# A change to a kernel

A Trainium2 kernel in raw Bass. Each change is traced through the code before it is run; then its result is given, and at the end why.

## The inputs

From the reference program:

~~~python
kernel_name = 'mk_audio_tower_d1_tok_audfeat256_r4_8ae835'
~~~

The reference program's inputs, by name, type and shape:

~~~text
x: float32 [64, 64, 256]
L0_tok_w: float32 [1, 64]
L0_tok_b: float32 [1]
L0_attn_wq: float32 [1024, 64]
L0_attn_wkv: float32 [128, 64]
L0_attn_wo: float32 [64, 1024]
L0_attn_q_norm_w: float32 [64]
L0_attn_k_norm_w: float32 [64]
L0_ffn_router_w: float32 [8, 64]
L0_ffn_w1: float32 [8, 64, 64]
L0_ffn_b1: float32 [8, 64]
L0_ffn_w2: float32 [8, 64, 64]
L0_ffn_b2: float32 [8, 64]
~~~

## The kernel

This version passes the check below. Parts that the changes do not touch are left out, as marked.

~~~python
from contextlib import ExitStack
import numpy as np
import concourse.bass as bass
from concourse import mybir
F32 = mybir.dt.float32
F32R = mybir.dt.float32r
I32 = mybir.dt.int32
ALU = mybir.AluOpType
ACT = mybir.ActivationFunctionType
AX = mybir.AxisListType.X
B, F, TIME, K = 64, 64, 256, 8
W = TIME // K
D = F
H = 16
E = 8
P = 128
NPAIR = H // 2
HALVES = 2
RB = B // HALVES
NT = RB * W // P
TOK = NT * P
NJ = B // 2 // HALVES
EPS_LN = 1e-5
EPS_RMS = 1.1920929e-07
# ... lines 25 to 30 stand in the diff
    [0, P, D, D, W, 32, (E // 2) * P, NPAIR * 32, E]).tolist()
def shape_constants():
    c = np.zeros((P, C_END), np.float32)
# ... lines 34 to 36 left out
    theta = np.arange(W, dtype=np.float32)[:, None] * freqs[None, :].astype(np.float32)
    cos, sin = np.cos(theta).astype(np.float32), np.sin(theta).astype(np.float32)
    c[:, C_COS:C_SIN] = np.repeat(cos, 2, axis=1)[p % W]
    c[:, C_SIN:C_MASK] = (np.repeat(sin, 2, axis=1) * np.tile([-1.0, 1.0], D // 2))[p % W]
    c[:, C_MASK:C_ROW] = np.where(np.arange(W)[None, :] <= (p % W)[:, None], 0.0, NEG)
    q = np.arange(32)
    c[:, C_ROW:C_SELC] = (p[:, None] % 64) == (32 * (q // 16) + q % 16)[None, :]
    for pr in range(E // 2):
# ... lines 45 to 48 left out
        for h2 in range(2):
# ... lines 50 to 52 left out
    for h2 in range(2):
# ... lines 54 to 58 left out
def pe_order():
    jobs = []
    def add(region, *key):
        jobs.append((key, region))
    turn = [0]
    def add01(*key):
        add("P%d" % (turn[0] % 2), *key)
        turn[0] += 1
    def attention(hf, extra, between={}):
        for T in range(NT + 4):
            if T < NT:
                add01("S", hf, T)
            if 3 <= T < NT + 3:
# ... lines 72 to 78 stand in the diff
    def one(region, *key):
        return lambda: add(region, *key)
    add("B5", "score", 0)
    add("P2", "wb", 0, 0)
    add("P0", "wb", 0, 1)
    add("B4", "hT", 0)
    add("P2", "wb", 0, 2)
    add("B5", "xT", 0)
    add("P2", "wb", 0, 3)
    turn[0] = 1
    add01("A", 0, 0, 0)
# ... lines 90 to 96 left out
    add("B4", "kv", 1)
    add("B5", "score", 1)
    add01("A", 0, 1, 2)
    add01("A", 0, 1, 3)
    for k in range(8):
        add01("D", 0, k)
        if k == 0:
            add("B5", "ss", 0)
        if k in (1, 3, 5, 7):
            add("P2", "wb", 1, k // 2)
        if k == 4:
# ... lines 108 to 115 stand in the diff
    for q in range(4):
        add01("A", 1, 1, q)
        if q == 0:
            add("B4", "yT", 1)
    add("P2", "KT", 1)
    for k in range(8):
        add01("D", 1, k)
        if k == 0:
            add("B5", "ss", 1)
        if k == 4:
            add("B4", "ssT", 1)
# ... lines 127 to 155 stand in the diff
def audio_tower(nc, x, tok_w_t, tok_b, wq_t, wkv_t, wo_t, q_norm_w, k_norm_w, router_t, w1_t, b1_t, w2, b2,
                const, rot, out):
    jobs = pe_order()
    region_of, use_of, uses = {}, {}, {}
    for key, region in jobs:
        uses[region] = uses.get(region, 0) + 1
        region_of[key], use_of[key] = region, uses[region]
    with ExitStack() as ctx:
        def sb(name, shape, dt=F32):
            return ctx.enter_context(nc.sbuf_tensor(name, shape, dt))
        def sem(name):
            return ctx.enter_context(nc.semaphore(name))
        ps = {r: ctx.enter_context(nc.psum_tensor("ps_" + r, [P, 1024], F32)) for r in ("P0", "P1", "P2")}
        ps |= {r: ctx.enter_context(nc.psum_tensor("ps_" + r, [P, 512], F32)) for r in ("B4", "B5")}
        filled = {r: sem("filled_" + r) for r in ps}
        freed = {r: sem("freed_" + r) for r in ps}
        qr_sb = sb("qr_sb", [P, RB, NPAIR, W])
        raw = qr_sb[:, :, :, :].rearrange("p b a t -> p (b a t)")
        wq_raw, wkv_raw, w1_raw, router_raw = (raw[:, a:b] for a, b in ((0, 1024), (1024, 1152), (1152, 1664), (1664, 1672)))
# ... lines 175 to 180 left out
        norm_w = sb("norm_w", [P, 2, D])
        key_gain = sb("key_gain", [P, D])
        tokb_sb = sb("tokb_sb", [P, 1])
        wz = sb("wz", [P, 64])
        wqT = sb("wqT", [P, 2, H * D], F32R)
        wkvT = sb("wkvT", [P, 2, P], F32R)
        routerT = sb("routerT", [P, 2, E], F32R)
        w1s = sb("w1s", [P, 2, E * D], F32R)
# ... lines 189 to 196 left out
        prod = sb("prod", [P, 2, 4 * TIME])
        pooledT = sb("pooledT", [P, NJ * W])
        after_x = x_sb[:, :, :].rearrange("p j t -> p (j t)")
        value_block = after_x[:, 0:RB * P].rearrange("p (b m) -> p b m", b=RB)
# ... lines 201 to 213 left out
        kv_sb = sb("kv_sb", [P, NT, P])
# ... lines 215 to 223 left out
        xs2 = xs
        rt = sb("rt", [P, 8, NT, E])
        r1 = sb("r1", [P, 6, NT])
        gate = sb("gate", [P, HALVES * NT, 2 * E], F32R)
        hid = rot_sb[:, :, :].rearrange("p t m -> p (t m)").rearrange("p (r n) -> p r n", r=E // 2)
        z_sb = y_sb
# ... lines 230 to 236 stand in the diff
        block = ctx.enter_context(nc.Block())
        def wait_filled(eng, *key):
            r = region_of[key]
            eng.wait_ge(filled[r], use_of[key])
            return ps[r]
        def is_freed(*key):
            return freed[region_of[key]]
        def wait_freed(eng, *key):
            eng.wait_ge(freed[region_of[key]], use_of[key])
        def rotated(k):
            return qr_sb[:, :, :, 4 * k:4 * k + 4].rearrange("p b a t -> p t a b")
        def square_slot_free(eng, hf, p):
            if p >= SQ_RING:
                eng.wait_ge(S["squares_used"], (NPAIR - 1) * hf + p - SQ_RING + 1)
            elif hf:
                wait_filled(eng, "PT", 0, NT - 1)
# ... lines 253 to 262 stand in the diff
                    sp.dma_start(x_sb[:, j:j + 8, :], xv[:, j:j + 8, :]).then_inc(s_x[hf][g], 16)
            sp.dma_start(w1_raw[0:64, :], w1_t).then_inc(s_wff, 16)
            sp.dma_start(w1_raw[64:128, :], w1_t).then_inc(s_wff, 16)
            sp.dma_start(rot_sb[:, :, :], rot.rearrange("p (t m) -> p t m", t=W)).then_inc(s_rot, 16)
            sp.dma_start(w2_sb[:, :, :], w2.rearrange("(a e) f m -> (e f) a m", e=2)).then_inc(s_wff, 16)
            sp.dma_start(b1_sb[:, :], b1_t).then_inc(s_wff, 16)
            sp.dma_start(woT[:, :, :], wo_t.rearrange("p (a m) -> p a m", a=NPAIR)).then_inc(s_wo, 16)
            sp.wait_ge(S["zeroed"], 1)
            sp.dma_start(b2_sb[0:E, :], b2).then_inc(s_wff, 16)
            sp.dma_start(b2_sb[E:2 * E, :], b2).then_inc(s_wff, 16)
            ov = out.rearrange("(J j c) w f -> c j w J f", c=2, j=4)
            n = 0
            for s, (t0, nt) in enumerate(SEG):
                wait_freed(sp, "zT", s)
                r = h2_sb[:, t0:t0 + nt, :].rearrange("p (J c) f -> p c J f", c=2)
                for c in range(2):
                    for j4 in range(4):
                        sp.dma_start(ov[c, j4, :, t0 // 2:(t0 + nt) // 2, :],
                                     r[32 * j4:32 * j4 + 32, c, :, :]).then_inc(s_out, 16)
                        n += 16
            sp.wait_ge(s_out, n)
        @block.gpsimd
        def _(pool):
            def rows(n):
                return prob[:, n % PROB_RING, :, :, :, :].rearrange("p g j h s -> p (g j h) s")
            def scale(hf, T):
# ... lines 289 to 292 left out
                nc.gpsimd.tensor_tensor(rows(n), rows(n), r.unsqueeze(2).to_broadcast([P, 16, W]),
                                        ALU.mult).then_inc(S["logits_ready"], 1)
            def normalise(hf, T):
                n = NT * hf + T
                pool.wait_ge(S["prob_sums"], n + 1)
                nc.gpsimd.tensor_tensor(rows(n), rows(n), row_stat[:, n % PROB_RING, 2, :].unsqueeze(2).to_broadcast([P, 16, W]),
                                        ALU.mult).then_inc(S["prob_ready"], 1)
            nc.gpsimd.memset(wz[:, :], 0.0).then_inc(S["wz_zero"], 1)
            nc.gpsimd.memset(b2_sb[:, :], 0.0).then_inc(S["zeroed"], 1)
            def squares(hf, p):
                wait_freed(pool, "A", hf, 0, p // 2)
                square_slot_free(pool, hf, p)
                nc.gpsimd.tensor_tensor(sq_sb[:, p % SQ_RING, 0:512], q_sb[:, p, 0:512], q_sb[:, p, 0:512],
                                        ALU.mult).then_inc(S["q_squared_p"], 1)
            steps = [0]
            def link(ins):
                steps[0] += 1
                ins.then_inc(S["pool_link"], 1)
                pool.wait_ge(S["pool_link"], steps[0])
            def rope(hf):
                wait_freed(pool, "kv", 2 * hf)
                wait_freed(pool, "kv", 2 * hf + 1)
                mul = nc.gpsimd.tensor_tensor
                k, b = kv_sb[:, :, 0:D], key_tmp[:, :, :]
                cos, sin = (cst[:, o:o + D].unsqueeze(1).to_broadcast([P, NT, D]) for o in (C_COS, C_SIN))
                kp, bp, sp_ = (a.rearrange("p n (i c) -> p n i c", c=2) for a in (k, b, sin))
                for c in range(2):
                    link(mul(bp[:, :, :, c], kp[:, :, :, 1 - c], sp_[:, :, :, c], ALU.mult))
# ... lines 321 to 335 stand in the diff
                    for p in range(NPAIR):
                        squares(hf, p)
                for T in range(NT + 1):
                    if T < NT:
                        scale(hf, T)
                    if T >= 1:
# ... lines 342 to 351 stand in the diff
                act.dma_start(wq_raw[r, :], wq_t).then_inc(s_wq, 16)
                act.dma_start(wkv_raw[r, :], wkv_t).then_inc(s_wsm, 16)
                act.dma_start(router_raw[r, :], router_t).then_inc(s_wsm, 16)
            act.dma_start(norm_w[:, 0, :], q_norm_w.rearrange("(a d) -> a d", a=1).to_broadcast([P, D])).then_inc(s_wsm, 16)
            act.dma_start(norm_w[:, 1, :], k_norm_w.rearrange("(a d) -> a d", a=1).to_broadcast([P, D])).then_inc(s_wsm, 16)
            def copy(o, i):
# ... lines 358 to 363 stand in the diff
                nc.scalar.activation(pool_w[r, :], score_sb[r, :], ACT.Exp).then_inc(S["pool_exp"], 1)
            def h_out(q):
                t = wait_filled(act, "hT", q)
                copy(h_sb[:, 4 * q:4 * q + 4, :], t[:, 0:256].rearrange("p (n f) -> p n f", f=D)).then_inc(is_freed("hT", q), 1)
            def xs_hi(q):
                t = wait_filled(act, "xT", q)
                if q >= 2:
                    wait_filled(act, "A", 0, 1, 3)
                    wait_filled(act, "kv", 1)
                copy(xs[:, 512 * (q % 2):512 * (q % 2) + 512], t[:, :]).then_inc(S["xs_hi"], 1)
# ... lines 374 to 380 stand in the diff
                t = wait_filled(act, "KT", hf)
                act.wait_ge(S["zeroed"], 3)
                if hf:
                    wait_filled(act, "S", 0, NT - 1)
                for h2 in range(2):
                    r = slice(64 * h2, 64 * h2 + 64)
                    i = copy(key_block[r, 0:RB, W * h2:W * h2 + W], t[r, :].rearrange("p (b s) -> p b s", s=W))
                i.then_inc(is_freed("KT", hf), 1)
            def q_out(hf, c, q):
                t = wait_filled(act, "A", hf, c, q)
                if hf and q == 0:
                    wait_filled(act, "OP", c)
                copy(q_sb[:, 2 * q:2 * q + 2, 512 * c:512 * c + 512], t[:, :].rearrange("p (a n) -> p a n", a=2))\
                    .then_inc(is_freed("A", hf, c, q), 1)
            def q_square(hf, p):
                wait_freed(act, "A", hf, 1, p // 2)
                square_slot_free(act, hf, p)
                nc.scalar.activation(sq_sb[:, p % SQ_RING, 512:1024], q_sb[:, p, 512:1024],
                                     ACT.Square).then_inc(S["q_squared"], 1)
            def qr_out(hf, k):
                t = wait_filled(act, "D", hf, k)
# ... lines 402 to 410 stand in the diff
                    wait_filled(act, "PV", 0, NT - 1)
# ... lines 412 to 421 stand in the diff
                act.wait_ge(S["logits_ready"], n + 1)
                e = prob[:, n % PROB_RING, :, :, :, :].rearrange("p g j h s -> p (g j h s)")
                nc.scalar.activation(e, e, ACT.Exp).then_inc(S["prob_exp"], 1)
            def attended_out(hf, T):
                t = wait_filled(act, "PV", hf, T)
                if T == 0:
                    wait_filled(act, "D", hf, 7)
                copy(o_sb[:, :, P * T:P * T + P].rearrange("p a (j t) -> p j a t", j=4),
                     t[:, :].rearrange("p (j a t) -> p j a t", j=4, a=NPAIR)).then_inc(is_freed("PV", hf, T), 1)
# ... lines 431 to 434 left out
            def attn(hf, extra):
                for T in range(NT + 4):
                    if 3 <= T < NT + 3:
                        probT_out(hf, T - 3)
                    if T >= 4:
                        attended_out(hf, T - 4)
                    if T < NT:
                        exp_out(hf, T)
                    for f in extra.get(T, []):
                        f()
            def y_out(q):
                t = wait_filled(act, "OP", q)
                if q == 2:
                    wait_filled(act, "zT", 0)
                o = 256 * (q % 2)
                copy(y_sb[:, o:o + 256], t[:, 0:256]).then_inc(is_freed("OP", q), 1)
            def xs2_hi(s):
                t0, nt = SEG[s]
                t = wait_filled(act, "x2T", s)
                if s == 0:
                    wait_filled(act, "A", 1, 1, 3)
                    wait_filled(act, "kv", 3)
                elif s == 1:
                    wait_filled(act, "L1", 0, 3)
                    wait_filled(act, "lg", 0)
                copy(xs2[:, P * (t0 % NT):P * (t0 % NT + nt)], t[:, 0:P * nt]).then_inc(S["xs2_hi"], 1)
            def gate_exp(s):
                nt = SEG[s][1]
                wait_freed(act, "lg", s)
                nc.scalar.activation(rt[:, 0, 0:nt, :], rt[:, 0, 0:nt, :], ACT.Exp).then_inc(S["gate_exp"], 1)
            def gateT_out(s):
                t0, nt = SEG[s]
                t = wait_filled(act, "cT", s)
                if s:
                    wait_filled(act, "L2", 0)
                act.wait_ge(S["zeroed"], 4)
                copy(gateT[0:2 * E, P * (t0 % NT):P * (t0 % NT + nt)], t[0:2 * E, 0:P * nt]).then_inc(is_freed("cT", s), 1)
            def gelu(s):
                t0, nt = SEG[s]
                if s == 0:
                    act.wait_ge(s_wff, 96)
                wait_filled(act, *(("L2", 0) if s else ("D", 1, 7)))
                for i in range(nt // 2):
                    t = wait_filled(act, "L1", s, i)
                    n = 8 // nt
                    for a in range(n):
                        pr = n * i + a
                        ins = nc.scalar.activation(hid[:, pr, P * (t0 % NT):P * (t0 % NT + nt)],
                                                   t[:, P * nt * a:P * nt * (a + 1)], ACT.Gelu, bias=b1_sb[:, pr:pr + 1])
                    ins.then_inc(is_freed("L1", s, i), 1)
            def z_out(s):
                n = 64 * SEG[s][1]
                o = 256 * (s == 2)
                t = wait_filled(act, "L2", s)
# ... lines 489 to 504 stand in the diff
            q_out(0, 0, 0)
            h_out(1)
            for q in range(1, 4):
                q_out(0, 0, q)
            xs_hi(1)
            q_out(0, 1, 0)
            q_out(0, 1, 1)
            kv_out(0)
            kv_out(1)
# ... lines 514 to 547 stand in the diff
            xs2_hi(2)
            gate_exp(2)
            gelu(2)
            z_out(1)
            gateT_out(2)
            z_out(2)
        @block.vector
        def _(dve):
            chain = [0]
            def link(ins):
                chain[0] += 1
                ins.then_inc(S["dve_link"], 1)
                dve.wait_ge(S["dve_link"], chain[0])
            tt, ts, red, stt = (nc.vector.tensor_tensor, nc.vector.tensor_scalar, nc.vector.tensor_reduce,
# ... lines 562 to 564 left out
            def rsqrt(y, v, t):
                link(ts(t.bitcast(I32), v.bitcast(I32), 1, None, ALU.logical_shift_right))
                link(ts(y.bitcast(I32), t.bitcast(I32), -1.0, float(RSQRT_MAGIC), ALU.mult, ALU.add))
                for step in range(3):
                    link(tt(t, y, y, ALU.mult))
                    link(stt(out=t, in0=t, scalar=-0.5, in1=v, op0=ALU.mult, op1=ALU.mult))
                    last = stt(out=y, in0=t, scalar=1.5, in1=y, op0=ALU.add, op1=ALU.mult)
                    if step < 2:
                        link(last)
                return last
            dve.wait_ge(s_cst, 16)
# ... lines 576 to 595 stand in the diff
                sc, pw = score_sb[r, :], pool_w[r, :]
                mx, sm, inv = (win_stat[r, i, :] for i in range(3))
                dve.wait_ge(s_tokw, 48)
                ts(sc, t[r, 0:TIME], tokb_sb[r, :], None, ALU.add).then_inc(is_freed("score", hf), 1)
                wait_freed(dve, "score", hf)
                v = sc.rearrange("p (w k) -> p w k", k=K)
                link(red(mx, v, AX, ALU.max))
                tt(v, v, bc(mx, K), ALU.subtract).then_inc(S["score_shift"], 1)
                dve.wait_ge(S["pool_exp"], hf + 1)
                v = pw.rearrange("p (w k) -> p w k", k=K)
                link(red(sm, v, AX, ALU.add))
                link(nc.vector.reciprocal(inv, sm))
                link(tt(v, v, bc(inv, K), ALU.mult))
                other = slice(64 - 64 * hf, 128 - 64 * hf)
                link(nc.vector.tensor_copy(pool_ws[r, hf, :], pw))
                tt(pool_ws[other, hf, :], pw, pool_ws[r, hf, :].bitcast(F32), ALU.subtract)\
                    .then_inc(S["pool_w_ready"], 1)
            def pool_sum(hf, i):
                n = 4 * hf + i
# ... lines 615 to 627 stand in the diff
                link(red(sm, h, AX, ALU.add))
                link(ts(nm, sm, 1.0 / D, None, ALU.mult))
                link(tt(dev, h, bc(nm, D), ALU.subtract))
                link(tt(sqd, dev, dev, ALU.mult))
                link(red(ss, sqd, AX, ALU.add))
                link(ts(v, ss, 1.0 / D, EPS_LN, ALU.mult, ALU.add))
                link(rsqrt(y, v, t))
                d2 = dev.unsqueeze(2).to_broadcast([P, nt, 2, D])
                y2 = y.unsqueeze(2).unsqueeze(3).to_broadcast([P, nt, 2, D])
                return tt(o, d2, y2, ALU.mult)
            def ln1(q, nq):
                for i in range(q, q + nq):
                    wait_freed(dve, "hT", i)
                if q == 2:
                    wait_filled(dve, "xT", 1)
                c = 4 * (q % 2)
                layernorm(ln_sb[:, c:c + 4 * nq, :, :], h_sb[:, 4 * q:4 * (q + nq), :], 4 * nq).then_inc(S["ln_ready"], nq)
            def xs_lo(q):
                t = wait_filled(dve, "xT", q)
                dve.wait_ge(S["xs_hi"], q + 1)
# ... lines 648 to 655 stand in the diff
                link(ts(v, ss, 1.0 / D, EPS_RMS, ALU.mult, ALU.add))
                link(rsqrt(y, v, t))
                a = ktmp[:, 0, :, :]
                link(tt(a, kv_sb[:, :, 0:D], bc(y, D), ALU.mult))
                if hf:
                    wait_filled(dve, "KT", 0)
                g = key_gain[:, :].unsqueeze(1).unsqueeze(1).to_broadcast([P, NT, 2, D])
                tt(kn[:, :, :, :], a.unsqueeze(2).to_broadcast([P, NT, 2, D]), g, ALU.mult)\
# ... lines 664 to 681 left out
            def shift(hf, T):
# ... lines 683 to 690 left out
                tt(e16, sv, m, ALU.add).then_inc(is_freed("S", hf, T), 1)
# ... lines 692 to 695 left out
                tt(e, e, bc(mx, W), ALU.subtract).then_inc(S["scores_shifted"], 1)
# ... lines 697 to 703 left out
            def attn(hf, extra):
                for T in range(NT + 1):
                    if T < NT:
                        shift(hf, T)
                    if T >= 1:
                        sums(hf, T - 1)
                    for f in extra.get(T, []):
                        f()
            def ln2(s):
                t0, nt = SEG[s]
                for q in range(t0 // 4, (t0 + nt) // 4):
                    t = wait_filled(dve, "yT", q)
                    tv = t[:, 0:256].rearrange("p (i c m) -> p c i m", c=2, m=D)
                    h, h2 = (b[:, 4 * q:4 * q + 4, :].rearrange("p (c i) m -> p c i m", c=2) for b in (h_sb, h2_sb))
                    tt(h2, tv, h, ALU.add).then_inc(is_freed("yT", q), 1)
                    wait_freed(dve, "yT", q)
                h2 = h2_sb[:, t0:t0 + nt, :]
                wait_filled(dve, *(("x2T", 0) if s else ("xT", 3)))
                o = ln2_sb[:, t0 % NT:t0 % NT + nt, :, :]
                layernorm(o, h2, nt).then_inc(S["ln2_ready"], 1)
                dve.wait_ge(S["ln2_ready"], s + 1)
                link(tt(h2, h2, o[:, :, 0, :], ALU.add))
            def xs2_lo(s):
                t0, nt = SEG[s]
                t = wait_filled(dve, "x2T", s)
                dve.wait_ge(S["xs2_hi"], s + 1)
                o = xs2[64:128, P * (t0 % NT):P * (t0 % NT + nt)]
                tt(o, t[64:128, 0:P * nt], o.bitcast(F32), ALU.subtract).then_inc(is_freed("x2T", s), 1)
            def router(s):
# ... lines 733 to 737 left out
                tt(rt[:, 0, 0:nt, :], lg, bc(m0, E), ALU.subtract).then_inc(is_freed("lg", s), 1)
            def top2(s):
# ... lines 740 to 743 left out
                dve.wait_ge(S["gate_exp"], s + 1)
# ... lines 745 to 764 left out
                tt(g[:, :, E:2 * E], cc, g[:, :, 0:E].bitcast(F32), ALU.subtract).then_inc(S["gate_ready"], 1)
            def gate_hidden(s, i):
                t0, nt = SEG[s]
                n = 8 // nt
                wait_freed(dve, "L1", s, i)
                t = wait_filled(dve, "cb", s, i)
                h = hid[:, n * i:n * (i + 1), P * (t0 % NT):P * (t0 % NT + nt)]
                tt(h, t[:, :].rearrange("p (a n) -> p a n", a=n), h, ALU.mult).then_inc(is_freed("cb", s, i), 1)
            def finish(s):
                t0, nt = SEG[s]
                t = wait_filled(dve, "zT", s)
                tv = t[:, 0:64 * nt].rearrange("p (i c m) -> p c i m", c=2, m=D)
                r = h2_sb[:, t0:t0 + nt, :].rearrange("p (c i) m -> p c i m", c=2)
# ... lines 778 to 784 stand in the diff
                pool_sum(0, 2)
                xs_lo(0)
# ... lines 787 to 801 stand in the diff
                query_scales(1)
# ... lines 803 to 817 stand in the diff
                for i in range(2):
                    gate_hidden(2, i)
                finish(2)
            blocks()
        @block.tensor
        def _(pe):
# ... lines 824 to 831 left out
            def score(hf):
                pe.wait_ge(s_tokw, 48)
                o = claim("score", hf)
                for g in range(2):
                    pe.wait_ge(s_x[hf][g], 16)
                    for jj in range(8):
                        i = mm(o[64 * hf + 32 * g:64 * hf + 32 * g + 32, 0:TIME], wz[:, 30 - 2 * jj:62 - 2 * jj],
                               x_sb[:, NJ * hf + 8 * g + jj, :], start=jj == 0, stop=jj == 7)
                done(i, "score", hf)
            def wb(hf, q):
                pe.wait_ge(S["selectors"], 1)
                pe.wait_ge(S["pool_w_ready"], hf + 1)
                o = claim("wb", hf, q)
                for j in range(4):
                    jj = 4 * q + j
                    i = mm(o[:, TIME * j:TIME * (j + 1)], row_sel[:, 2 * jj:2 * jj + 2, :].rearrange("p a f -> p (a f)"),
# ... lines 848 to 854 stand in the diff
                    i = turn(o[:, P * j:P * j + P], pooledT[:, c:c + P], ident)
                done(i, "hT", q)
            def xT(q):
                pe.wait_ge(S["ln_ready"], q + 1)
                o = claim("xT", q)
                for T in range(4):
                    i = turn(o[:, P * T:P * T + P], ln_sb[:, 4 * (q % 2) + T, :, :].rearrange("p c d -> p (c d)"), ident)
# ... lines 862 to 868 stand in the diff
                    for part in range(2):
# ... lines 870 to 876 stand in the diff
                    p = 2 * q + a
                    for part in range(2):
                        i = mm(o[:, 512 * a:512 * a + 512], wqT[:, part, P * p:P * p + P], xs[:, 512 * c:512 * c + 512],
# ... lines 880 to 904 left out
            def Dj(hf, k):
                pe.wait_ge(s_rot, 16)
# ... lines 907 to 910 left out
                qv = q_sb[:, :, :].rearrange("p a (b t) -> p a b t", t=W)
                for t in range(4):
# ... lines 913 to 919 stand in the diff
                    wait_freed(pe, "D", hf, 6)
                    wait_freed(pe, "D", hf, 7)
                    wait_freed(pe, "KT", hf)
                o = claim("S", hf, T)
                for g in range(2):
                    for j4 in range(4):
                        b = 4 * T + j4
                        i = mm(o[:, 512 * g + P * j4:512 * g + P * j4 + P],
# ... lines 928 to 938 left out
                                 ident)
                done(i, "PT", hf, T)
# ... lines 941 to 947 stand in the diff
                           probT[:, n % 2, j4 // 2, :, :].rearrange("p g n -> p (g n)"), start=True, stop=True)
                done(i, "PV", hf, T)
            def OP(q):
                wait_freed(pe, "PV", q // 2, 4 * (q % 2) + 3)
                pe.wait_ge(s_wo, 16)
# ... lines 953 to 972 left out
            def lg(s):
# ... lines 974 to 976 left out
                for T in range(nt):
                    c = P * (t0 % NT + T)
                    for part in range(2):
                        i = mm(o[:, E * T:E * T + E], xs2[:, c:c + P], routerT[:, part, :],
                               start=part == 0, stop=part == 1)
                done(i, "lg", s)
            def cT(s):
                t0, nt = SEG[s]
                pe.wait_ge(S["gate_ready"], s + 1)
                o = claim("cT", s)
                for T in range(nt):
                    i = turn(o[0:2 * E, P * T:P * T + P], gate[:, t0 + T, :].bitcast(F32), ident)
                done(i, "cT", s)
# ... lines 990 to 996 stand in the diff
                    for part in range(2):
                        ins = mm(o[:, 512 * c:512 * c + 512], w1s[:, part, P * pr:P * pr + P],
                                 xs2[:, x0:x0 + 512], start=part == 0, stop=part == 1)
                done(ins, "L1", s, i)
            def cb(s, i):
                t0, nt = SEG[s]
                pe.wait_ge(S["selectors"], 2)
                wait_freed(pe, "cT", s)
                o = claim("cb", s, i)
                for c in range(2):
                    pr, x0 = (i, 512 * c) if nt == 8 else (2 * i + c, P * (t0 % NT))
                    ins = mm(o[:, 512 * c:512 * c + 512], expert_sel[:, pr, :], gateT[:, x0:x0 + 512], start=True, stop=True)
                done(ins, "cb", s, i)
            def L2(s):
                t0, nt = SEG[s]
                pe.wait_ge(s_wff, 96)
                o = claim("L2", s)
                n = 64 * nt
                col = [P * (t0 % NT) + n * c for c in range(2)]
                for c in range(2):
                    mm(o[64 * c:64 * c + 64, 0:n], b2_sb[:, :], gateT[:, col[c]:col[c] + n].bitcast(F32),
                       start=True, stop=False)
                for pr in range(4):
                    wait_freed(pe, "cb", s, pr * nt // 8)
                    for c in range(2):
                        i = mm(o[64 * c:64 * c + 64, 0:n], w2_sb[:, pr, :], hid[:, pr, col[c]:col[c] + n],
                               start=False, stop=pr == 3)
                done(i, "L2", s)
            run = {"score": score, "wb": wb, "hT": hT, "xT": xT, "kv": kv, "A": A,
                   "KT": KT, "ss": lambda hf: None, "ssT": ssT, "D": Dj, "S": Sj, "PT": PT, "PV": PV, "OP": OP,
# ... lines 1027 to 1048 left out
~~~

## The check

Each version is built for the chip and then run in the instruction-level simulator with its race detector on. The run must end, and the outputs must be finite and agree with the reference within bounds. A version can fail by a data race, a semaphore race, a deadlock, NaN or inf, wrong values, a read of memory that it has not written, or a refusal by the build. The simulator fills memory that was never written with NaN and refuses most reads of bytes that still belong to an earlier tile.

## Change 1, to the kernel above

~~~diff
--- before.py
+++ after.py
@@ -25,6 +25,7 @@
 NEG = -1e30
 RSQRT_MAGIC = 0x5F3759DF
 SEG = [(0, NT), (NT, NT // 2), (NT + NT // 2, NT // 2)]
+GPSIMD_SUMS = [(2,), (1, 2)]
 SQ_RING = 4
 PROB_RING = 4
 C_ID, C_COS, C_SIN, C_MASK, C_ROW, C_SELC, C_ONES, C_IDX, C_END = np.cumsum(
@@ -72,7 +73,9 @@
                 add("B4", "PT", hf, T - 3)
             for f in between.get(T, []):
                 f()
-            if T >= 4:
+            if T > NT:
+                add01("PV", hf, T - 4)
+            elif T >= 4:
                 add("P2", "PV", hf, T - 4)
             for f in extra.get(T, []):
                 f()
@@ -108,8 +111,8 @@
             add("B4", "ssT", 0)
         if k == 6:
             add("P2", "KT", 0)
-    attention(0, {1: [one("B5", "hT", 2), one("B5", "hT", 3)], 4: [one("B5", "xT", 2), one("B5", "xT", 3)],
-                  5: [one("B5", "kv", 2), one("B5", "kv", 3)],
+    attention(0, {1: [one("B5", "hT", 2), one("B4", "hT", 3)], 4: [one("B5", "xT", 2)], 5: [one("B5", "xT", 3)],
+                  6: [one("B5", "kv", 2)], 7: [one("B5", "kv", 3)],
                   8: [one("B5", "OP", 0)], 9: [lambda: add01("A", 1, 0, 0), lambda: add01("A", 1, 0, 1)],
                   10: [lambda: add01("A", 1, 0, 2)], 11: [lambda: add01("A", 1, 0, 3), one("B4", "yT", 0)]})
     add("B5", "OP", 1)
@@ -127,29 +130,30 @@
             add("P2", "x2T", 0)
         if k == 6:
             add("B5", "lg", 0)
-    for i in range(4):
-        add01("L1", 0, i)
-    add("P2", "cT", 0)
-    attention(1, {**{i: [one("P2", "cb", 0, i)] for i in range(4)},
-                  4: [one("B5", "L2", 0)], 6: [one("B4", "zT", 0)],
+    add01("L1", 0, 0)
+    add01("L1", 0, 1)
+    add("P2", "L1", 0, 2)
+    attention(1, {0: [one("P2", "L1", 0, 3)], 1: [one("P2", "cT", 0), one("P2", "cb", 0, 0)],
+                  2: [one("P2", "cb", 0, 1)], 3: [one("P2", "cb", 0, 2)], 4: [one("P2", "cb", 0, 3)],
+                  5: [one("B5", "L2", 0)], 6: [one("B4", "zT", 0)],
                   7: [one("B5", "OP", 2)], 10: [one("B5", "x2T", 1)], 11: [one("B5", "lg", 1)]},
               {8: [one("B4", "yT", 2)]})
     add("B5", "OP", 3)
+    add("B4", "yT", 3)
     for i in range(2):
         add01("L1", 1, i)
-    add("B4", "yT", 3)
     add("P2", "cT", 1)
-    for i in range(2):
-        add("P2", "cb", 1, i)
+    add("P2", "cb", 1, 0)
     add("B5", "x2T", 2)
+    add("P2", "cb", 1, 1)
     add("B4", "lg", 2)
     for i in range(2):
         add01("L1", 2, i)
     add("B5", "L2", 1)
+    add("P2", "cT", 2)
+    add("P2", "cb", 2, 0)
     add("B4", "zT", 1)
-    add("P2", "cT", 2)
-    for i in range(2):
-        add("P2", "cb", 2, i)
+    add("P2", "cb", 2, 1)
     add("B5", "L2", 2)
     add("B4", "zT", 2)
     return jobs
@@ -230,7 +234,7 @@
         s_cst, s_rot, s_tokw, s_wq, s_wsm, s_wff, s_wo, s_out = (
             sem(n) for n in ("cst_in", "rot_in", "tokw_in", "wq_in", "wsmall_in", "wffn_in", "wo_in", "out_stored"))
         s_x = [[sem(f"x_in{h}{g}") for g in range(2)] for h in range(HALVES)]
-        names = ("wz_zero zeroed weights_hi weights_ready selectors dve_link score_shift pool_exp pool_w_ready pooled "
+        names = ("wz_zero zeroed weights_hi weights_ready selectors dve_link score_shift pool_exp pool_w_ready pooled pooled_p "
                  "ln_ready xs_hi kn_ready values_in q_squared q_squared_p squares_used keys_rotated pool_link scales_moved scores_shifted logits_ready prob_exp "
                  "prob_sums prob_ready ln2_ready xs2_hi gate_exp gate_ready").split()
         S = {n: sem(n) for n in names}
@@ -253,10 +257,6 @@
         @block.sync
         def _(sp):
             xv = x.rearrange("(j c) f t -> (c f) j t", c=2)
-            sp.wait_ge(S["wz_zero"], 1)
-            sp.dma_start(wz[0:64, 30:31], tok_w_t).then_inc(s_tokw, 16)
-            sp.dma_start(wz[64:128, 31:32], tok_w_t).then_inc(s_tokw, 16)
-            sp.dma_start(tokb_sb[:, :], tok_b.rearrange("(a o) -> a o", a=1).to_broadcast([P, 1])).then_inc(s_tokw, 16)
             for hf in range(HALVES):
                 for g in range(2):
                     j = NJ * hf + 8 * g
@@ -321,15 +321,37 @@
                 link(mul(k, k, cos, ALU.mult))
                 link(mul(k, k, b, ALU.add))
                 mul(b, k, k, ALU.mult).then_inc(S["keys_rotated"], 1)
+            def lo_part(parts, raw_w):
+                nc.gpsimd.tensor_tensor(parts[:, 1, :], raw_w, parts[:, 0, :].bitcast(F32), ALU.subtract)\
+                    .then_inc(S["weights_ready"], 1)
+            def window_sum(hf, i):
+                n = 4 * hf + i
+                wait_freed(pool, "wb", hf, i)
+                v = prod[:, n % 2, :].rearrange("p (w k) -> p w k", k=K)
+                add_ = nc.gpsimd.tensor_tensor
+                link(add_(v[:, :, 0:4], v[:, :, 0:4], v[:, :, 4:8], ALU.add))
+                link(add_(v[:, :, 0:2], v[:, :, 0:2], v[:, :, 2:4], ALU.add))
+                if hf:
+                    wait_filled(pool, "hT", 1)
+                add_(pooledT[:, 4 * W * i:4 * W * (i + 1)].unsqueeze(2), v[:, :, 0:1], v[:, :, 1:2], ALU.add)\
+                    .then_inc(S["pooled_p"], 1)
+            for n, (parts, raw_w) in enumerate(((wqT, wq_raw), (wkvT, wkv_raw), (routerT, router_raw))):
+                pool.wait_ge(S["weights_hi"], n + 1)
+                lo_part(parts, raw_w)
+            window_sum(0, 2)
+            pool.wait_ge(s_wff, 32)
+            link(nc.gpsimd.tensor_copy(w1s[:, 0, :], w1_raw))
+            lo_part(w1s, w1_raw)
             pool.wait_ge(s_cst, 16)
             for p in range(4):
                 squares(0, p)
+            wait_freed(pool, "wb", 0, 3)
+            nc.gpsimd.memset(value_block[:, :, :], 0.0).then_inc(S["zeroed"], 1)
             rope(0)
-            pool.wait_ge(S["pooled"], 4)
-            nc.gpsimd.memset(value_block[:, :, :], 0.0).then_inc(S["zeroed"], 1)
             for p in range(4, NPAIR):
                 squares(0, p)
-            pool.wait_ge(S["pooled"], 7)
+            window_sum(1, 1)
+            window_sum(1, 2)
             nc.gpsimd.memset(key_block[:, :, :], 0.0).then_inc(S["zeroed"], 1)
             for hf in range(HALVES):
                 if hf:
@@ -342,10 +364,14 @@
                         normalise(hf, T - 1)
                 if hf == 0:
                     rope(1)
-                    pool.wait_ge(S["pooled"], 8)
+                    wait_filled(pool, "wb", 1, 3)
                     nc.gpsimd.memset(gateT[:, :].bitcast(F32), 0.0).then_inc(S["zeroed"], 1)
         @block.scalar
         def _(act):
+            act.wait_ge(S["wz_zero"], 1)
+            act.dma_start(wz[0:64, 30:31], tok_w_t).then_inc(s_tokw, 16)
+            act.dma_start(wz[64:128, 31:32], tok_w_t).then_inc(s_tokw, 16)
+            act.dma_start(tokb_sb[:, :], tok_b.rearrange("(a o) -> a o", a=1).to_broadcast([P, 1])).then_inc(s_tokw, 16)
             act.dma_start(cst[:, :], const).then_inc(s_cst, 16)
             for c in range(2):
                 r = slice(D * c, D * c + D)
@@ -358,6 +384,9 @@
                 return nc.scalar.activation(o, i, ACT.Copy)
             act.wait_ge(s_wq, 32)
             copy(wqT[:, 0, :], wq_raw).then_inc(S["weights_hi"], 1)
+            act.wait_ge(s_wsm, 16 * 6)
+            copy(wkvT[:, 0, :], wkv_raw).then_inc(S["weights_hi"], 1)
+            copy(routerT[:, 0, :], router_raw).then_inc(S["weights_hi"], 1)
             def pool_exp(hf):
                 r = slice(64 * hf, 64 * hf + 64)
                 act.wait_ge(S["score_shift"], hf + 1)
@@ -374,7 +403,7 @@
             def kv_out(q):
                 t = wait_filled(act, "kv", q)
                 if q == 2:
-                    act.wait_ge(S["values_in"], 2)
+                    act.wait_ge(S["values_in"], 4)
                 copy(kv_sb[:, 4 * (q % 2):4 * (q % 2) + 4, :], t[:, 0:512].rearrange("p (n f) -> p n f", f=P))\
                     .then_inc(is_freed("kv", q), 1)
             def keys_in(hf):
@@ -402,9 +431,9 @@
                 if k == 0 and hf:
                     wait_filled(act, "S", 0, NT - 1)
                 elif k == 0:
-                    act.wait_ge(S["weights_ready"], 5)
+                    act.wait_ge(S["weights_ready"], 4)
                 copy(rotated(k), t[:, :].rearrange("p (t a b) -> p t a b", t=4, a=NPAIR)).then_inc(is_freed("D", hf, k), 1)
-            def values_in(hf, half):
+            def values_in(hf, j4):
                 wait_freed(act, "kv", 2 * hf)
                 wait_freed(act, "kv", 2 * hf + 1)
                 if hf:
@@ -412,10 +441,9 @@
                 else:
                     act.wait_ge(S["zeroed"], 2)
                 vb = value_block[:, :, :].rearrange("p (n j) m -> p n j m", j=4)
-                for j4 in (2 * half, 2 * half + 1):
-                    for h2 in range(2):
-                        q = 2 * (j4 % 2) + h2
-                        i = copy(vb[32 * q:32 * q + 32, :, j4, D * h2:D * h2 + D], kv_sb[32 * j4:32 * j4 + 32, :, D:2 * D])
+                for h2 in range(2):
+                    q = 2 * (j4 % 2) + h2
+                    i = copy(vb[32 * q:32 * q + 32, :, j4, D * h2:D * h2 + D], kv_sb[32 * j4:32 * j4 + 32, :, D:2 * D])
                 i.then_inc(S["values_in"], 1)
             def exp_out(hf, T):
                 n = NT * hf + T
@@ -489,16 +517,17 @@
                 wait_filled(act, "yT", s + 1)
                 copy(z_sb[:, o:o + n], t[:, 0:n]).then_inc(is_freed("L2", s), 1)
             def squares_and_rotated(hf):
-                for p in range(4):
+                qr_out(hf, 0)
+                for p in range(4, 8):
                     q_square(hf, p)
-                qr_out(hf, 0)
-                q_square(hf, 4)
-                q_square(hf, 5)
-                qr_out(hf, 1)
-                q_square(hf, 6)
-                q_square(hf, 7)
-                qr_out(hf, 2)
-                qr_out(hf, 3)
+                for k in range(1, 4):
+                    qr_out(hf, k)
+            def queries_and_squares(hf, c1):
+                for q in c1:
+                    q_out(hf, 1, q)
+                    if q < 2:
+                        q_square(hf, 2 * q)
+                        q_square(hf, 2 * q + 1)
             pool_exp(0)
             h_out(0)
             xs_hi(0)
@@ -514,34 +543,31 @@
             q_out(0, 1, 2)
             pool_exp(1)
             q_out(0, 1, 3)
+            for p in range(4):
+                q_square(0, p)
             squares_and_rotated(0)
-            values_in(0, 0)
-            qr_out(0, 4)
-            qr_out(0, 5)
-            values_in(0, 1)
-            qr_out(0, 6)
-            qr_out(0, 7)
+            for k in range(4, 8):
+                values_in(0, k - 4)
+                qr_out(0, k)
             keys_in(0)
-            attn(0, {1: [lambda: h_out(2), lambda: h_out(3)], 4: [lambda: xs_hi(2), lambda: xs_hi(3)],
-                     5: [lambda: kv_out(2), lambda: kv_out(3)], 8: [lambda: y_out(0)],
+            attn(0, {1: [lambda: h_out(2), lambda: h_out(3)], 4: [lambda: xs_hi(2)], 5: [lambda: xs_hi(3)],
+                     6: [lambda: kv_out(2)], 7: [lambda: kv_out(3)], 8: [lambda: y_out(0)],
                      9: [lambda: q_out(1, 0, 0), lambda: q_out(1, 0, 1)], 10: [lambda: q_out(1, 0, 2)],
                      11: [lambda: q_out(1, 0, 3)]})
             y_out(1)
-            for q in range(4):
-                q_out(1, 1, q)
+            queries_and_squares(1, range(4))
+            squares_and_rotated(1)
             keys_in(1)
-            squares_and_rotated(1)
             qr_out(1, 4)
             xs2_hi(0)
             qr_out(1, 5)
             values_in(1, 0)
             qr_out(1, 6)
+            values_in(1, 1)
             gate_exp(0)
             qr_out(1, 7)
-            values_in(1, 1)
             gelu(0)
-            gateT_out(0)
-            attn(1, {5: [lambda: z_out(0)], 7: [lambda: y_out(2)], 10: [lambda: xs2_hi(1)], 11: [lambda: gate_exp(1)]})
+            attn(1, {0: [lambda: values_in(1, 2)], 1: [lambda: gateT_out(0), lambda: values_in(1, 3)], 5: [lambda: z_out(0)], 7: [lambda: y_out(2)], 10: [lambda: xs2_hi(1)], 11: [lambda: gate_exp(1)]})
             y_out(3)
             gelu(1)
             gateT_out(1)
@@ -576,20 +602,10 @@
             nc.vector.tensor_copy(row_sel[:, :, :], bc(cst[:, C_ROW:C_SELC], D)).then_inc(S["selectors"], 1)
             nc.vector.tensor_copy(expert_sel[:, :, :], cst[:, C_SELC:C_ONES].rearrange("p (a n) -> p a n", n=P))\
                 .then_inc(S["selectors"], 1)
-            def split(parts, raw_w):
-                link(nc.vector.tensor_copy(parts[:, 0, :], raw_w))
-                return tt(parts[:, 1, :], raw_w, parts[:, 0, :].bitcast(F32), ALU.subtract)
-            def attention_weights():
+            def key_gains():
                 dve.wait_ge(s_wsm, 16 * 6)
-                split(wkvT, wkv_raw).then_inc(S["weights_ready"], 1)
-                split(routerT, router_raw).then_inc(S["weights_ready"], 1)
-                stt(out=key_gain[:, :], in0=norm_w[:, 0, :], scalar=float(D) ** -0.5, in1=norm_w[:, 1, :],
-                    op0=ALU.mult, op1=ALU.mult).then_inc(S["weights_ready"], 1)
-                dve.wait_ge(S["weights_hi"], 1)
-                tt(wqT[:, 1, :], wq_raw, wqT[:, 0, :].bitcast(F32), ALU.subtract).then_inc(S["weights_ready"], 1)
-            def w1_split():
-                dve.wait_ge(s_wff, 96)
-                split(w1s, w1_raw).then_inc(S["weights_ready"], 1)
+                link(stt(out=key_gain[:, :], in0=norm_w[:, 0, :], scalar=float(D) ** -0.5, in1=norm_w[:, 1, :],
+                         op0=ALU.mult, op1=ALU.mult))
             def pool_softmax(hf):
                 r = slice(64 * hf, 64 * hf + 64)
                 t = wait_filled(dve, "score", hf)
@@ -615,13 +631,18 @@
                 t = wait_filled(dve, "wb", hf, i)
                 j = NJ * hf + 4 * i
                 pr = prod[:, n % 2, :]
+                sent = [m for m in range(n - 1) if m % 4 in GPSIMD_SUMS[m // 4]]
+                if sent:
+                    dve.wait_ge(S["pooled_p"], len(sent))
                 tt(pr, t[:, :], x_sb[:, j:j + 4, :].rearrange("p j t -> p (j t)"), ALU.mult)\
                     .then_inc(is_freed("wb", hf, i), 1)
                 wait_freed(dve, "wb", hf, i)
                 if hf and i == 0:
                     wait_filled(dve, "hT", 1)
-                i_ = red(pooledT[:, 4 * W * i:4 * W * (i + 1)], pr.rearrange("p (w k) -> p w k", k=K), AX, ALU.add)
-                i_.then_inc(S["pooled"], 1)
+                if i in GPSIMD_SUMS[hf]:
+                    return
+                red(pooledT[:, 4 * W * i:4 * W * (i + 1)], pr.rearrange("p (w k) -> p w k", k=K), AX, ALU.add)\
+                    .then_inc(S["pooled"], 1)
             def layernorm(o, h, nt):
                 sm, nm, ss, v, y, t = (stat[:, i, 0:nt] for i in range(6))
                 dev, sqd = ktmp[:, 0, 0:nt, :], ktmp[:, 1, 0:nt, :]
@@ -648,8 +669,6 @@
                 o = xs[64:128, 512 * (q % 2):512 * (q % 2) + 512]
                 tt(o, t[64:128, :], o.bitcast(F32), ALU.subtract).then_inc(is_freed("xT", q), 1)
             def keys(hf):
-                if hf == 0:
-                    dve.wait_ge(S["weights_ready"], 3)
                 dve.wait_ge(S["keys_rotated"], hf + 1)
                 ss, v, y, t = (stat[:, i, 0:NT] for i in range(4))
                 link(red(ss, key_tmp[:, :, :], AX, ALU.add))
@@ -778,7 +797,6 @@
                 tt(r, tv, r, ALU.add).then_inc(is_freed("zT", s), 1)
             def blocks():
                 pool_softmax(0)
-                attention_weights()
                 pool_sum(0, 0)
                 pool_sum(0, 1)
                 ln1(0, 1)
@@ -787,15 +805,15 @@
                 pool_sum(0, 3)
                 ln1(1, 1)
                 xs_lo(1)
-                w1_split()
                 pool_softmax(1)
+                key_gains()
                 keys(0)
                 pool_sum(1, 0)
                 pool_sum(1, 1)
                 ssq_out(0)
                 pool_sum(1, 2)
                 query_scales(0)
-                attn(0, {0: [lambda: pool_sum(1, 3)], 2: [lambda: ln1(2, 2)], 4: [lambda: xs_lo(2), lambda: xs_lo(3)]})
+                attn(0, {0: [lambda: pool_sum(1, 3)], 2: [lambda: ln1(2, 2)], 4: [lambda: xs_lo(2)], 5: [lambda: xs_lo(3)]})
                 keys(1)
                 ln2(0)
                 ssq_out(1)
@@ -803,15 +821,15 @@
                 xs2_lo(0)
                 router(0)
                 top2(0)
-                attn(1, {**{i: [lambda i=i: gate_hidden(0, i)] for i in range(4)}, 7: [lambda: finish(0)]})
+                attn(1, {**{i + 1: [lambda i=i: gate_hidden(0, i)] for i in range(4)}, 6: [lambda: finish(0)]})
                 ln2(1)
                 xs2_lo(1)
                 router(1)
                 top2(1)
                 ln2(2)
-                for i in range(2):
-                    gate_hidden(1, i)
+                gate_hidden(1, 0)
                 xs2_lo(2)
+                gate_hidden(1, 1)
                 router(2)
                 top2(2)
                 finish(1)
@@ -848,7 +866,10 @@
                            pool_ws[:, hf, :], start=True, stop=True)
                 done(i, "wb", hf, q)
             def hT(q):
-                pe.wait_ge(S["pooled"], 2 * (q + 1))
+                by_pool = sum(m % 4 in GPSIMD_SUMS[m // 4] for m in range(2 * q + 2))
+                pe.wait_ge(S["pooled"], 2 * q + 2 - by_pool)
+                if by_pool:
+                    pe.wait_ge(S["pooled_p"], by_pool)
                 o = claim("hT", q)
                 for j in range(2):
                     c = P * (2 * (q % 2) + j)
@@ -862,7 +883,7 @@
                 done(i, "xT", q)
             def kv(q):
                 wait_freed(pe, "xT", q)
-                pe.wait_ge(S["weights_ready"], 1)
+                pe.wait_ge(S["weights_ready"], 2)
                 o = claim("kv", q)
                 for T in range(4):
                     x_ = xs[:, 512 * (q % 2) + P * T:512 * (q % 2) + P * T + P]
@@ -870,7 +891,7 @@
                         i = mm(o[:, P * T:P * T + P], x_, wkvT[:, part, :], start=part == 0, stop=part == 1)
                 done(i, "kv", q)
             def A(hf, c, q):
-                pe.wait_ge(S["weights_ready"], 4)
+                pe.wait_ge(S["weights_ready"], 1)
                 wait_freed(pe, "xT", 2 * hf + c)
                 o = claim("A", hf, c, q)
                 for a in range(2):
@@ -913,7 +934,7 @@
                     i = mm(o[:, 256 * t:256 * t + 256], rot_sb[:, 4 * k + t, :], qv[:, :, :, 4 * k + t],
                            start=True, stop=True)
                 done(i, "D", hf, k)
-                for p in {0: (0, 1), 1: (2, 3), 2: (4, 5), 3: (6, 7)}.get(k, ()):
+                for p in {0: (0, 1, 2, 3), 2: (4, 5, 6, 7)}.get(k, ()):
                     square_sums(hf, p)
             def Sj(hf, T):
                 if T == 0:
@@ -941,7 +962,7 @@
             def PV(hf, T):
                 n = NT * hf + T
                 wait_freed(pe, "PT", hf, T)
-                pe.wait_ge(S["values_in"], 2 * (hf + 1))
+                pe.wait_ge(S["values_in"], 4 * (hf + 1))
                 o = claim("PV", hf, T)
                 for j4 in range(4):
                     i = mm(o[:, 256 * j4:256 * j4 + 256], value_block[:, 4 * T + j4, :],
@@ -990,7 +1011,7 @@
             def L1(s, i):
                 t0, nt = SEG[s]
                 wait_freed(pe, "x2T", s)
-                pe.wait_ge(S["weights_ready"], 5)
+                pe.wait_ge(S["weights_ready"], 4)
                 o = claim("L1", s, i)
                 for c in range(2):
                     pr, x0 = (i, 512 * c) if nt == 8 else (2 * i + c, P * (t0 % NT))
~~~

### Trace

1. The hunks in order.
 - `GPSIMD_SUMS = [(2,), (1, 2)]`: three window sums move to gpsimd.
 - `pe_order`: PV(5..7) go to P0/P1; hT(3) to B4; xT(2,3) and kv(2,3) are spread over T=4..7; L1(0,2..3), cT, cb, yT(3) and the tail are reordered.
 - Semaphore `pooled_p` is added.
 - sync: the wz and tok_b DMAs move to scalar.
 - gpsimd: `lo_part`, `window_sum` and the w1 split are added; the memset waits change.
 - scalar: `weights_hi` goes to 3; `values_in` is per j4; squares and extras are reordered.
 - vector: the splits are removed, `key_gains` is added, and pool_sum gets a `sent` wait and an early return.
 - tensor: the counts of hT, kv, A, PV and L1 change, as do the trips of `square_sums`.

2. Does `weights_ready` still mean what its readers need? Only gpsimd increments it in the printed code: wqT 1, wkvT 2, routerT 3, w1s 4. A waits 1, kv waits 2, L1 and `qr_out(0,0)` wait 4. The scalar copies give `weights_hi` 1, 2, 3 in the same order, and `pool.wait_ge(S["weights_hi"], n + 1)` matches. `key_gain` is now written and linked on vector before `keys(0)`. `qr_sb` overlays `wq_raw`..`router_raw`, and the wait for 4 covers all the raw reads. This closes.

3. Do the sums count correctly? `pooled` comes from n=0,1,3,4,7 and `pooled_p` from n=2,5,6. hT(0): 2 and none. hT(1): 3 and 1. hT(2): 4 and 2. hT(3): 5 and 3. All match. Slot reuse of `prod`: n=4 (slot 0, after n=2) has `sent=[2]` and waits 1; n=5 and n=6 wait 1, their predecessors n=3 and n=4 being vector's; n=7 (slot 1, after n=5) has `sent=[2,5]` and waits 2. This closes.

4. Is `window_sum` legal and chained? `prod` and `pooledT` are SBUF and no operand is PSUM. `v` is [P,128,8]; 4+4, 2+2 and 1+1 folds end in 128 columns, equal to `4 * W`. The folds are linked by `pool_link`. For hf=1 it waits hT(1) before overwriting `pooledT`. It closes.

5. Memsets over `x_sb` and `row_sel`. `value_block` covers 32*128 = 4096 floats, j=0..15; the wait on freed wb(0,3) follows the last x read of half 0. `key_block` follows `window_sum(1, 2)`, after wb(1,2) is freed, equivalent to the old seventh sum for the x reads. For `gateT`, which lies over `row_sel`, the wait is `wait_filled(pool, "wb", 1, 3)`, which covers tensor's reads of `row_sel` in wb. These reads are ordered.

6. The w1 split. Gpsimd does `pool.wait_ge(s_wff, 32)` and then `tensor_copy(w1s[:, 0, :], w1_raw)`. Who increments `s_wff`? Sync issues, with no wait between them: `w1_raw[0:64, :]` +16, `w1_raw[64:128, :]` +16, rot on `s_rot`, `w2_sb` +16, `b1_sb` +16, then woT, and after `zeroed` the two b2 loads +16 each. The total is 96. The removed `w1_split` waited 96, the full sum, as `gelu` and L2 do.
 Can 32 be reached without both w1 halves? Nothing holds w2 or b1 until w1 has landed. The Trainium skill's DMA page says completion is not FIFO per issuing engine, and that when two DMAs in flight share a semaphore a partial count can be filled by a later DMA's engine completions. So w1 lower half plus b1, or a mixture of partial engine increments, gives 32 while `w1_raw[64:128]` is still being written.

7. Could something else order it? Before this wait gpsimd has waited `weights_hi` 1..3 (from `s_wq`, `s_wsm`, scalar's DMAs) and freed wb(0,2), which depends on scores and `s_x[0]`, whose loads precede w1. None waits for w1. `s_rot` is not waited here either. The x loads land on their own semaphores. The wait is therefore ambiguous: different increments can meet it. The consequence would be a read of `w1_raw` with no completion edge.

8. Is there a deadlock in the first half? Scalar waits `s_wsm` 96 before `pool_exp(0)`; all six DMAs are issued earlier on its queue, and wz is released by gpsimd's first memset. Gpsimd `window_sum(0, 2)` needs vector's pool_sum(0,2), after `ln1(0, 1)`, which needs scalar `h_out(0)`; none needs gpsimd beyond the weights already split. Square sums: D(0,0) needs p=0..3 from both engines, made before `qr_out(0,0)`; p=4..7 use the ring after those sums and are needed at k=2. wb(1,3) follows KT(0) on P2, freed by `keys_in(0)` after D(0,7). No cycle.

9. Second half. L1(0,3) comes after S(1,0) on the tensor queue; `gelu(0)` frees L1(0,0) for S and L1(0,2) for L1(0,3). cT at T=1 is freed by `gateT_out(0)` in scalar's T=1, after `exp_out(1,1)`, whose S(1,1) precedes cT. cb(0,i) is consumed at vector T=i+1; L2 at T=5 follows cb(0,3). zT at T=6 meets `finish(0)` at T=6, before PT at T=7 needs B4. `values_in` reaches 8 at scalar T=1, before PV(1,0) at T=4.
 Tail: cb(1,0), x2T(2), cb(1,1) match vector's gate_hidden, xs2_lo, gate_hidden; zT(1) precedes cb(2,1), and vector runs `finish(1)` before `gate_hidden(2,0)`. No cycle.

10. Moved regions in the first half: PV(0,5) on P0/P1 at T=9 is followed by A(1,0,0) and A(1,0,1); scalar evacuates PV first, then A in the same order. xT(2), xT(3), kv(2), kv(3) on B5 are freed in issue order by xs_lo and kv_out. These close.

11. Weighing. Counts, aliases and queue order hold. The remaining fault is `pool.wait_ge(s_wff, 32)` on a semaphore that four ungated DMAs raise concurrently to 64. It is a fault of the semaphore itself, not dependent on schedule for a detector of ambiguous waits; a plain data race on `w1_raw` is the same fault's other name. The remaining doubt is whether the simulator treats one queue's DMAs as ordered; the skill's chip description says they are not. The forecast is a semaphore race.

Verdict before the run: it fails with a semaphore race (chance of passing: 24 in 100).

### Result

The version failed with a semaphore race.

~~~text
SemaphoreRace: Pool (I-110) waits for semaphore $115 wffn_in >= 32, which can be met by SP (I-56) (incremented it to 16), SP (I-57) (incremented it to 32) and also by SP (I-63) (incremented it to 80), SP (I-64) (incremented it to 96): on hardware the wait may pass after either.
~~~

## Trying a fix

Step 6 found this wait. I-56 and I-57 are the `w1_raw` halves; the rivals at 80 and 96 are the two `b2_sb` loads, not the `b1_sb` load step 6 picked. Only 96, the full sum, is unambiguous, as `gelu` and `L2` already wait.

~~~diff
--- before.py
+++ after.py
@@ -340,5 +340,5 @@
                 lo_part(parts, raw_w)
             window_sum(0, 2)
-            pool.wait_ge(s_wff, 32)
+            pool.wait_ge(s_wff, 96)
             link(nc.gpsimd.tensor_copy(w1s[:, 0, :], w1_raw))
             lo_part(w1s, w1_raw)
~~~

Six printed loads of 16 make 96, so no increment is left over to meet the wait early. The new risk is a deadlock, since the `b2_sb` loads wait for `zeroed` at 1; gpsimd's own memset raises that before it reaches this wait, and no printed load before them waits on anything later. A second race hidden behind the first, perhaps at the moved memsets or in a left-out line, is the main remaining doubt. Chance of passing: 80 in 100.

The patched version passed the check.

The pass confirms that 96 removes the ambiguity and that the check finds no deadlock or second fault behind it; the patched version was not run on a chip. It cures the fault but adds more order than needed: the w1 split now also waits for the `w2_sb`, `b1_sb` and `b2_sb` loads, none of which it reads, so their overlap with it is given up. The change's other hunks passed only together.

## Why change 1 failed

The deciding rule is on the Trainium skill's DMA page: completion is not FIFO per issuing engine, and DMAs in flight that share a semaphore can fill each other's count. Before the change, `w1_split` waited for the full sum of `s_wff`, so all its loads had landed, whichever came first. A chip could read a w1 half before it lands; that was not run.

The trace in hindsight. Step 6 decided it, but left the b2 loads out of its candidates. Step 11's "four ungated DMAs raise concurrently to 64" is incomplete: the b2 loads wait only for `zeroed`, which gpsimd raises before its own wait, so six loads can be in flight. The message names the b2 loads and not `w2_sb` or `b1_sb`, so it settles step 11's doubt about one queue's order for the b2 loads alone. The patched version keeps the counts and orders closed in steps 2 to 5 and 8 to 10; steps 5 and 8 to 10 rest partly on left-out lines.

To carry over. When a wait on a semaphore shared by several DMAs asks for less than their full sum, list the increments that it does not count. Each is safe when it is ordered after the wait or after the increments that the wait counts; one ordered after neither can meet the wait in their place, as the `b2_sb` loads could here.
